# A change to a kernel

A Trainium2 kernel in raw Bass. Each change is traced through the code before it is run; then its result is given, and at the end why.

## The inputs

From the reference program:

~~~python
kernel_name = 'mk_xattn_seq_d2_seqx_r8_737aa5'
~~~

The reference program's inputs, by name, type and shape:

~~~text
x: float32 [16, 128, 256]
ctx_2048: float32 [16, 128, 256]
mask_Bx1xSxS2_ff0: float32 [16, 1, 128, 128]
L0_xattn_Wq: float32 [256, 256]
L0_xattn_bq: float32 [256]
L0_xattn_Wk: float32 [256, 64]
L0_xattn_bk: float32 [64]
L0_xattn_Wv: float32 [256, 64]
L0_xattn_bv: float32 [64]
L0_xattn_Wo: float32 [256, 256]
L0_xattn_bo: float32 [256]
L0_xattn_gamma: float32 [256]
L0_xattn_beta: float32 [256]
L1_xattn_Wq: float32 [256, 256]
L1_xattn_bq: float32 [256]
L1_xattn_Wk: float32 [256, 64]
L1_xattn_bk: float32 [64]
L1_xattn_Wv: float32 [256, 64]
L1_xattn_bv: float32 [64]
L1_xattn_Wo: float32 [256, 256]
L1_xattn_bo: float32 [256]
L1_xattn_gamma: float32 [256]
L1_xattn_beta: float32 [256]
~~~

## The kernel

This version passes the check below.

~~~python
from contextlib import ExitStack
import concourse.bass as bass
import numpy as np
from concourse import mybir
F32 = mybir.dt.float32
BF16 = mybir.dt.bfloat16
I32 = mybir.dt.int32
ALU = mybir.AluOpType
ACT = mybir.ActivationFunctionType
AX = mybir.AxisListType
P = 128
LAYERS, BATCH, L, S, D = 2, 16, 128, 128, 256
HEADS, KV, HD = 32, 8, 8
GROUP = HEADS // KV
KT = D // P
UNITS = LAYERS * BATCH
PARTS = 3
TERM_ROWS = PARTS * HD * PARTS
MAX_ROW = TERM_ROWS
STACK_ROWS = MAX_ROW + PARTS
RING, KEY_RING, PARTS_RING = 4, 3, 8
STORES = 4
STRIPS, PAIR = 4, 2
STRIP = 32
V_COLS = PAIR * (STRIPS * STRIP + HD)
KVD = KV * HD
SCALE = float(HD) ** -0.5
EPS = 1e-6
TWO_ONES = float(np.array([0x3F803F80], np.uint32).view(np.float32)[0])
CONTEXT_LOADS = (((0, 1), None), ((1, 2), None), ((2, 5), None), ((5, 8), None), ((8, 11), 0), ((11, 16), 1))
X_T_LOADS = (((0, 1), None), ((1, 2), None), ((2, 4), None), ((4, 8), 1), ((8, 12), 4), ((12, 16), 7))
X_LOADS = (((0, 2), 1), ((2, 5), 2), ((5, 8), 4), ((8, 12), 6), ((12, 16), 9))
ROWS_PHASE, W_O_PHASE, LATER_W_PHASE = 0, 2, 10
K_SLOT, V_SLOT = 3, 5
KV_PLAN = {0: ((2, 2, 2), (3, 4, 4), (4, 6, 6)), 1: ((5, 2, 2), (6, 4, 4), (7, 6, 6)),
           2: ((8, 2, 2), (9, 4, 4), (10, 6, 6))}
K_PLAN = {(t, slot): b for t, plan in KV_PLAN.items() for b, slot, _ in plan}
V_PLAN = {(t, slot): b for t, plan in KV_PLAN.items() for b, _, slot in plan}
for n, late in enumerate(range(11, BATCH)):
    K_PLAN[4 + 2 * n, K_SLOT] = late
    V_PLAN[5 + 2 * n, V_SLOT] = late
O_BANK_PHASES = 2
CLEARED = (0, 4, 8, 12, 16)
CLEAR_STEPS = 1 + LAYERS * PAIR
LAST_PHASE = UNITS + 4
def live(u):
    return 0 <= u < UNITS
def first_layer(u):
    return 0 <= u < BATCH
def need(engine, sem, count):
    if count > 0:
        engine.wait_ge(sem, count)
def group_of(loads, b):
    return next(n for n, ((low, high), _) in enumerate(loads) if low <= b < high)
def q_reads(u):
    return max(4 * u - 2, 0)
def keys_of(t):
    return [K_PLAN[t, slot] for slot in range(KV) if (t, slot) in K_PLAN]
def projected(plan, t, slot):
    return 2 + sum((at, s) < (t, slot) for at, s in plan)
def cross_attention(nc, x, x_t, c_t, mask, w_q, w_kv, w_o, b_q, b_k, b_v, rows, out):
    with ExitStack() as ctx:
        def sb(name, shape, dt):
            return ctx.enter_context(nc.sbuf_tensor(name, shape, dt))
        def sem(name):
            return ctx.enter_context(nc.semaphore(name))
        q_scratch = nc.dram_tensor("q_scratch", (UNITS, PARTS, P, KT * L), BF16).ap()
        k_scratch = nc.dram_tensor("k_scratch", (BATCH, PARTS, LAYERS, HD, KV * S), BF16).ap()
        x_sb = sb("x_sb", [P, BATCH, D], F32)
        xT_sb = sb("xT_sb", [P, BATCH, KT, L], F32)
        cT_sb = sb("cT_sb", [P, BATCH, KT, S], F32)
        mask_sb = sb("mask_sb", [P, BATCH, S], F32)
        wq_sb = sb("wq_sb", [P, LAYERS, KT, D], F32)
        wkv_sb = sb("wkv_sb", [P, KT, 2, LAYERS * KVD], F32)
        wo_sb = sb("wo_sb", [P, LAYERS, KT, D], F32)
        bq_sb = sb("bq_sb", [P, LAYERS, KT], F32)
        bq_scaled = sb("bq_scaled", [P, LAYERS, KT], F32)
        bk_sb = sb("bk_sb", [LAYERS * KVD, 1], F32)
        bv_sb = sb("bv_sb", [P, LAYERS, KVD], F32)
        rows_sb = sb("rows_sb", [P, LAYERS, 3, D], F32)
        identf = sb("identf", [P, P], F32)
        qT = sb("qT", [P, 2, KT * L], F32)
        kT = sb("kT", [P, KEY_RING, S], F32)
        q_rest = sb("q_rest", [P, KT * L], F32)
        k_rest = sb("k_rest", [P, S], F32)
        head_q_rest = sb("head_q_rest", [P, L], F32)
        head_k_rest = sb("head_k_rest", [P, S], F32)
        q_parts = sb("q_parts", [P, 2, PARTS, KT * L], BF16)
        k_parts = sb("k_parts", [P, PARTS_RING, PARTS, S], BF16)
        q_stack = sb("q_stack", [P, RING, HEADS, L], BF16)
        k_stack = sb("k_stack", [P, RING, KV, S], BF16)
        row_max = sb("row_max", [P, 2, HEADS], F32)
        max_neg = sb("max_neg", [PARTS * HEADS, L], F32)
        max_rest = sb("max_rest", [HEADS, L], F32)
        max_parts = sb("max_parts", [PARTS * HEADS, 2, L], BF16)
        v_ones = sb("v_ones", [P, LAYERS, BATCH, V_COLS], F32)
        probs = sb("probs", [P, 2, KV, GROUP * L], F32)
        oT_sb = sb("oT_sb", [P, GROUP * L], F32)
        recip = sb("recip", [P, 16, PAIR], F32)
        attn = sb("attn", [P, D], F32)
        attnT = sb("attnT", [P, KT, L], F32)
        x_bo = sb("x_bo", [P, 2, D], F32)
        z = sb("z", [P, D], F32)
        stats = sb("stats", [P, 6], F32)
        mean_var = sb("mean_var", [P, 2], F32)
        var_eps = sb("var_eps", [P, 1], F32)
        minus_half = sb("minus_half", [P, 1], F32)
        rstd = sb("rstd", [P, 1], F32)
        normed = sb("normed", [P, D], F32)
        scaled = sb("scaled", [P, D], F32)
        mask_top = sb("mask_top", [P, 2], F32)
        mask_any = sb("mask_any", [P, 2], F32)
        mask_most = sb("mask_most", [P, 1], F32)
        no_mask_flag = sb("no_mask_flag", [P, 1], I32)
        def bank(name):
            return ctx.enter_context(nc.psum_tensor(name, [P, 512], F32))
        s_bank = [bank("s_bank0"), bank("s_bank1")]
        t_bank = [bank("t_bank0"), bank("t_bank1")]
        oT_bank = bank("oT_bank")
        o_bank = bank("o_bank")
        qk_bank = bank("qk_bank")
        misc_bank = bank("misc_bank")
        weights_loaded = sem("weights_loaded")
        kv_weights_loaded = sem("kv_weights_loaded")
        biases_loaded = sem("biases_loaded")
        bv_loaded = sem("bv_loaded")
        rows_loaded = sem("rows_loaded")
        wo_loaded = sem("wo_loaded")
        later_weights_loaded = sem("later_weights_loaded")
        context_loaded = [sem(f"context_loaded{n}") for n in range(len(CONTEXT_LOADS))]
        x_t_loaded = [sem(f"x_t_loaded{n}") for n in range(len(X_T_LOADS))]
        x_loaded = [sem(f"x_loaded{n}") for n in range(len(X_LOADS))]
        mask_loaded = [sem("mask_loaded0"), sem("mask_loaded1")]
        ident_step = sem("ident_step")
        k_padded = sem("k_padded")
        v_padded = sem("v_padded")
        v_padded_later = sem("v_padded_later")
        bias_scaled = sem("bias_scaled")
        mask_step = sem("mask_step")
        mask_reduced = sem("mask_reduced")
        flag_ready = sem("flag_ready")
        q_projected = sem("q_projected")
        k_projected = sem("k_projected")
        v_projected = sem("v_projected")
        q_read = sem("q_read")
        k_read = sem("k_read")
        v_ready = sem("v_ready")
        head_q_split = sem("head_q_split")
        head_k_split = sem("head_k_split")
        q_split = sem("q_split")
        k_split = sem("k_split")
        q_stored = [sem("q_stored0"), sem("q_stored1")]
        k_stored = [sem(f"k_stored{n}") for n in range(STORES)]
        q_loaded = sem("q_loaded")
        k_loaded = sem("k_loaded")
        scores_ready = sem("scores_ready")
        max_done = sem("max_done")
        maxT_ready = sem("maxT_ready")
        max_negated = sem("max_negated")
        max_split = sem("max_split")
        max_loaded = sem("max_loaded")
        scoresT_ready = sem("scoresT_ready")
        exp_done = sem("exp_done")
        oT_ready = sem("oT_ready")
        oT_copied = sem("oT_copied")
        o_ready = sem("o_ready")
        recip_done = sem("recip_done")
        o_normed = sem("o_normed")
        attnT_ready = sem("attnT_ready")
        attnT_copied = sem("attnT_copied")
        proj_ready = sem("proj_ready")
        x_bo_ready = sem("x_bo_ready")
        norm_step = sem("norm_step")
        rstd_step = sem("rstd_step")
        affine_step = sem("affine_step")
        yT_ready = sem("yT_ready")
        yT_copied = sem("yT_copied")
        y_left = sem("y_left")
        NORM_STEPS = 4
        SPLIT_STEPS = 3
        MAX_STEPS = 4
        def wait_k_split(engine, b):
            if b == 0:
                engine.wait_ge(head_k_split, SPLIT_STEPS)
            else:
                engine.wait_ge(k_split, SPLIT_STEPS * b)
        block = ctx.enter_context(nc.Block())
        @block.sync
        def _(sp):
            def load_context(n):
                (low, high), _ = CONTEXT_LOADS[n]
                sp.dma_start(cT_sb[:, low:high], c_t.rearrange("p (b k) l -> p b k l", b=BATCH)[:, low:high]
                             ).then_inc(context_loaded[n], 16)
            def load_x_t(n):
                (low, high), _ = X_T_LOADS[n]
                sp.dma_start(xT_sb[:, low:high], x_t.rearrange("p (b k) l -> p b k l", b=BATCH)[:, low:high]
                             ).then_inc(x_t_loaded[n], 16)
            def load_x(n):
                (low, high), _ = X_LOADS[n]
                sp.dma_start(x_sb[:, low:high], x[low:high].rearrange("b l d -> l b d")).then_inc(x_loaded[n], 16)
            def store_q(u):
                if u == 0:
                    sp.wait_ge(head_q_split, 2 + SPLIT_STEPS)
                sp.wait_ge(q_split, SPLIT_STEPS * (u + 1))
                sp.dma_start(q_scratch[u].rearrange("a p n -> p a n"), q_parts[:, u % 2]).then_inc(q_stored[u % 2], 16)
            def store_k(b):
                wait_k_split(sp, b)
                need(sp, k_stored[b % STORES], 16 * (b // STORES))
                sp.dma_start(k_scratch[b].rearrange("c a d (h s) -> (a d h) c s", h=KV), k_parts[:, b % PARTS_RING]
                             ).then_inc(k_stored[b % STORES], 16)
            def load_q(u):
                need(sp, scoresT_ready, KV * (u - RING + 1))
                sp.wait_ge(q_stored[u % 2], 16 * (u // 2 + 1))
                need(sp, q_loaded, 16 * u)
                sp.dma_start(q_stack[0:TERM_ROWS, u % RING].rearrange("p h l -> p (h l)"),
                             q_scratch[u].rearrange("a (d h) n -> (a d) (h n)", d=HD).unsqueeze(1)
                             .broadcast_to([PARTS * HD, PARTS, HEADS * L])).then_inc(q_loaded, 16)
            def load_k(u):
                b, layer = u % BATCH, u // BATCH
                if layer == 0:
                    sp.wait_ge(k_stored[b % STORES], 16 * (b // STORES + 1))
                if u == 0:
                    sp.wait_ge(k_padded, 1)
                need(sp, k_loaded, 16 * PARTS * u)
                for part in range(PARTS):
                    sp.dma_start(k_stack[part * HD * PARTS:(part + 1) * HD * PARTS, u % RING].rearrange("p h s -> p (h s)"),
                                 k_scratch[b, :, layer].rearrange("c d n -> d c n")).then_inc(k_loaded, 16)
            def load_max(u):
                sp.wait_ge(max_split, MAX_STEPS * (u + 1))
                need(sp, max_loaded, 16 * u)
                sp.dma_start(q_stack[MAX_ROW:STACK_ROWS, u % RING],
                             max_parts[:, u % 2].rearrange("p (o l) -> p o l", o=1)).then_inc(max_loaded, 16)
            def head():
                sp.dma_start(wq_sb[:, 0], w_q[0].rearrange("(k p) n -> p k n", p=P)).then_inc(weights_loaded, 16)
                load_x_t(0)
                sp.dma_start(wkv_sb[:].rearrange("p k a n -> p k (a n)"),
                             w_kv.rearrange("(k p) n -> p k n", p=P)).then_inc(kv_weights_loaded, 16)
                load_context(0)
                load_x_t(1)
                load_context(1)
                sp.dma_start(bv_sb[:].rearrange("p a n -> p (a n)"), b_v.partition_broadcast(P)).then_inc(bv_loaded, 16)
                store_q(0)
                store_k(0)
                load_q(0)
                load_k(0)
                load_context(2)
                load_x_t(2)
                store_q(1)
                store_k(1)
                load_context(3)
            def phase(t):
                if live(t + 1):
                    load_q(t + 1)
                    load_k(t + 1)
                for b in keys_of(t - 1):
                    if b != t + 1:
                        store_k(b)
                for n, (_, at) in enumerate(CONTEXT_LOADS):
                    if at == t:
                        load_context(n)
                u = t - 5
                if live(u) and not first_layer(u):
                    sp.wait_ge(affine_step, 2 * (u + 1))
                    sp.dma_start(out[u - BATCH], x_sb[:, u - BATCH]).then_inc(y_left, 16)
                if live(t - 1):
                    load_max(t - 1)
                for n, (_, at) in enumerate(X_T_LOADS):
                    if at == t:
                        load_x_t(n)
                if t == ROWS_PHASE:
                    sp.dma_start(rows_sb[:].rearrange("p a r n -> p (a r n)"),
                                 rows.partition_broadcast(P)).then_inc(rows_loaded, 16)
                for n, (_, at) in enumerate(X_LOADS):
                    if at == t:
                        load_x(n)
                if t == W_O_PHASE:
                    sp.dma_start(wo_sb[:, 0], w_o[0].rearrange("(k p) n -> p k n", p=P)).then_inc(wo_loaded, 16)
                if t == LATER_W_PHASE:
                    sp.dma_start(wq_sb[:, 1], w_q[1].rearrange("(k p) n -> p k n", p=P)).then_inc(later_weights_loaded, 16)
                    sp.dma_start(wo_sb[:, 1], w_o[1].rearrange("(k p) n -> p k n", p=P)).then_inc(later_weights_loaded, 16)
                if live(t + 2):
                    store_q(t + 2)
                for b in keys_of(t):
                    if b == t + 2:
                        store_k(b)
            head()
            for t in range(LAST_PHASE + 1):
                phase(t)
            sp.wait_ge(y_left, 16 * BATCH)
            for n in range(STORES):
                sp.wait_ge(k_stored[n], 16 * BATCH // STORES)
            for n in range(2):
                sp.wait_ge(q_stored[n], 16 * UNITS // 2)
        @block.gpsimd
        def _(pool):
            def split(f, rest, parts, step, done):
                need(pool, step, done)
                nc.gpsimd.tensor_tensor(rest, f, parts[0], ALU.subtract).then_inc(step, 1)
                nc.gpsimd.tensor_tensor(parts[1], f, parts[0], ALU.subtract).then_inc(step, 1)
                pool.wait_ge(step, done + 2)
                nc.gpsimd.tensor_tensor(parts[2], rest, parts[1], ALU.subtract).then_inc(step, 1)
            def split_q(u):
                pool.wait_ge(q_read, q_reads(u + 1))
                n = L if u == 0 else KT * L
                split(qT[:, u % 2, 0:n], q_rest[:, 0:n], [q_parts[:, u % 2, a, 0:n] for a in range(PARTS)],
                      q_split, SPLIT_STEPS * u)
            def split_k(b):
                pool.wait_ge(k_read, 2 * (b + 1))
                split(kT[:, b % KEY_RING], k_rest[:], [k_parts[:, b % PARTS_RING, a] for a in range(PARTS)],
                      k_split, SPLIT_STEPS * (b - 1))
            def split_max(u):
                parts, done = max_parts[:, u % 2], MAX_STEPS * u
                pool.wait_ge(max_negated, u + 1)
                need(pool, max_loaded, 16 * (u - 1))
                nc.gpsimd.tensor_copy(parts, max_neg[:]).then_inc(max_split, 1)
                pool.wait_ge(max_split, done + 1)
                nc.gpsimd.tensor_tensor(max_rest[:], max_neg[0:HEADS], parts[0:HEADS], ALU.subtract).then_inc(max_split, 1)
                pool.wait_ge(max_split, done + 2)
                nc.gpsimd.tensor_tensor(parts[0:2 * HEADS], max_neg[0:2 * HEADS], parts[0:2 * HEADS], ALU.subtract
                                        ).then_inc(max_split, 1)
                pool.wait_ge(max_split, done + 3)
                nc.gpsimd.tensor_tensor(parts[0:HEADS], max_rest[:], parts[0:HEADS], ALU.subtract).then_inc(max_split, 1)
            def add_bias(u):
                layer, b = u // BATCH, u % BATCH
                if u == 0:
                    pool.wait_ge(rows_loaded, 16)
                if layer == 0:
                    pool.wait_ge(x_loaded[group_of(X_LOADS, b)], 16)
                else:
                    pool.wait_ge(affine_step, 2 * (b + 1))
                need(pool, norm_step, NORM_STEPS * (u - 2) + 1)
                nc.gpsimd.tensor_tensor(x_bo[:, u % 2], x_sb[:, b], rows_sb[:, layer, 0], ALU.add).then_inc(x_bo_ready, 1)
            def inverse_deviation(u):
                pool.wait_ge(norm_step, NORM_STEPS * u + 3)
                nc.gpsimd.tensor_scalar(var_eps[:], mean_var[:, 1:2], EPS, None, ALU.add).then_inc(rstd_step, 1)
                pool.wait_ge(rstd_step, 2 * u + 1)
                nc.gpsimd.tensor_tensor(rstd[:], var_eps[:], minus_half[:], ALU.pow).then_inc(rstd_step, 1)
            def affine(u):
                layer, b = u // BATCH, u % BATCH
                pool.wait_ge(norm_step, NORM_STEPS * (u + 1))
                nc.gpsimd.tensor_tensor(scaled[:], normed[:], rows_sb[:, layer, 1], ALU.mult).then_inc(affine_step, 1)
                pool.wait_ge(affine_step, 2 * u + 1)
                pool.wait_ge(x_bo_ready, u + 1)
                nc.gpsimd.tensor_tensor(x_sb[:, b], scaled[:], rows_sb[:, layer, 2], ALU.add).then_inc(affine_step, 1)
            def clear_values(n):
                low, high = CLEARED[n + 1:n + 3]
                nc.gpsimd.memset(v_ones[:, :, low:high], 0.0).then_inc(v_padded_later, 1)
                pool.wait_ge(v_padded_later, n * CLEAR_STEPS + 1)
                for layer in range(LAYERS):
                    for a in range(PAIR):
                        first = a * STRIPS * STRIP + PAIR * HD + a
                        nc.gpsimd.memset(v_ones[:, layer, low:high, first:first + 3 * STRIP + 1:STRIP], 1.0
                                         ).then_inc(v_padded_later, 1)
            def head():
                nc.gpsimd.memset(identf[:], 0.0).then_inc(ident_step, 1)
                nc.gpsimd.memset(minus_half[:], -0.5)
                pool.wait_ge(ident_step, 1)
                nc.gpsimd.affine_select(out=identf[:], in_=identf[:], compare_op=ALU.not_equal, fill=1.0, base=0,
                                        pattern=[[-1, P]], channel_multiplier=1).then_inc(ident_step, 1)
                clear_values(0)
                clear_values(1)
                split_q(0)
                pool.wait_ge(mask_step, 2)
                nc.gpsimd.partition_all_reduce(mask_any[:], mask_top[:], P, bass.bass_isa.ReduceOp.max
                                               ).then_inc(mask_reduced, 1)
                split_q(1)
                split_k(1)
                clear_values(2)
            def phase(t):
                if live(t - 5):
                    affine(t - 5)
                if live(t - 1):
                    split_max(t - 1)
                if live(t - 4):
                    inverse_deviation(t - 4)
                if live(t - 3):
                    add_bias(t - 3)
                if live(t + 2):
                    split_q(t + 2)
                for slot in range(KV):
                    if (t, slot) in K_PLAN:
                        split_k(K_PLAN[t, slot])
            head()
            for t in range(LAST_PHASE + 1):
                phase(t)
        @block.scalar
        def _(act):
            def exp(u, kv):
                act.wait_ge(scoresT_ready, KV * u + kv + 1)
                if kv == 0:
                    need(act, oT_ready, u - 1)
                nc.scalar.activation(probs[:, u % 2, kv], t_bank[kv % 2][:], ACT.Exp).then_inc(exp_done, 1)
            def read_q(u, k, bank):
                layer = u // BATCH
                act.wait_ge(q_projected, 1 if u == 0 else 2 * (u + 1))
                if k == 0 and u >= 2:
                    act.wait_ge(q_split, SPLIT_STEPS * (u - 1))
                    act.wait_ge(q_stored[u % 2], 16 * (u // 2))
                    if u == 2:
                        act.wait_ge(head_q_split, 2 + SPLIT_STEPS)
                for q in (qT[:, u % 2, k * L:(k + 1) * L], q_parts[:, u % 2, 0, k * L:(k + 1) * L]):
                    nc.scalar.activation(q, bank[:, k * L:(k + 1) * L], ACT.Identity,
                                         bias=bq_scaled[:, layer, k:k + 1], scale=SCALE).then_inc(q_read, 1)
            def read_k(b, source):
                act.wait_ge(k_projected, b + 1)
                if b >= KEY_RING:
                    wait_k_split(act, b - KEY_RING)
                if b >= PARTS_RING:
                    act.wait_ge(k_stored[b % STORES], 16 * ((b - PARTS_RING) // STORES + 1))
                for k in (kT[:, b % KEY_RING], k_parts[:, b % PARTS_RING, 0]):
                    nc.scalar.activation(k, source[:, 0:S], ACT.Identity, bias=bk_sb[:, 0:1]).then_inc(k_read, 1)
            def copy_oT(u):
                act.wait_ge(oT_ready, u + 1)
                need(act, o_ready, u)
                nc.scalar.activation(oT_sb[:], oT_bank[:], ACT.Copy).then_inc(oT_copied, 1)
            def copy_attnT(u):
                act.wait_ge(attnT_ready, u + 1)
                need(act, proj_ready, u)
                nc.scalar.activation(attnT[:], o_bank[:, 0:D].rearrange("p (k l) -> p k l", k=KT),
                                     ACT.Copy).then_inc(attnT_copied, 1)
            def copy_yT(u):
                act.wait_ge(yT_ready, u + 1)
                nc.scalar.activation(xT_sb[:, u], qk_bank[:, 0:D].rearrange("p (k l) -> p k l", k=KT),
                                     ACT.Copy).then_inc(yT_copied, 1)
            def head():
                act.dma_start(bq_sb[:], b_q).then_inc(biases_loaded, 16)
                act.dma_start(bk_sb[:], b_k).then_inc(biases_loaded, 16)
                act.wait_ge(biases_loaded, 32)
                nc.scalar.activation(bq_scaled[:], bq_sb[:], ACT.Copy, scale=SCALE).then_inc(bias_scaled, 1)
                for n in range(2):
                    low, high = n * BATCH // 2, (n + 1) * BATCH // 2
                    act.dma_start(mask_sb[:, low:high], mask[low:high].rearrange("b o l s -> l (b o) s")
                                  ).then_inc(mask_loaded[n], 16)
                act.wait_ge(bias_scaled, 1)
                read_q(0, 0, t_bank[0])
                read_k(0, qk_bank)
                read_q(1, 0, o_bank)
                read_q(1, 1, o_bank)
                read_k(1, oT_bank)
            def phase(t):
                def slot(kv):
                    if live(t - 2):
                        exp(t - 2, kv)
                    if kv == 1 and first_layer(t - 6):
                        copy_yT(t - 6)
                    if kv == 2 and live(t - 3):
                        copy_oT(t - 3)
                    if kv in (4, 5) and live(t + 2):
                        read_q(t + 2, kv - 4, qk_bank)
                    if kv == 6 and live(t - 3):
                        copy_attnT(t - 3)
                    if t <= O_BANK_PHASES:
                        if (t, kv) in K_PLAN:
                            read_k(K_PLAN[t, kv], o_bank)
                    elif kv == KV - 1 and (t, K_SLOT) in K_PLAN:
                        read_k(K_PLAN[t, K_SLOT], misc_bank)
                for kv in range(KV):
                    slot(kv)
            head()
            for t in range(LAST_PHASE + 1):
                phase(t)
        @block.vector
        def _(dve):
            def maximum(u, kv):
                dve.wait_ge(scores_ready, KV * u + kv + 1)
                if kv == 0:
                    need(dve, maxT_ready, u - 1)
                nc.vector.tensor_reduce(row_max[:, u % 2, GROUP * kv:GROUP * (kv + 1)],
                                        s_bank[kv % 2][:].rearrange("p (g s) -> p g s", g=GROUP),
                                        AX.X, ALU.max).then_inc(max_done, 1)
            def negate_max(u):
                dve.wait_ge(maxT_ready, u + 1)
                need(dve, max_split, MAX_STEPS * u)
                nc.vector.tensor_scalar(max_neg[:], misc_bank[0:PARTS * HEADS, 0:L], -1.0, None,
                                        ALU.mult).then_inc(max_negated, 1)
            def normalise(u):
                o = o_bank[:].rearrange("p (n c) -> p n c", c=STRIP)
                dve.wait_ge(o_ready, u + 1)
                nc.vector.reciprocal(recip[:], o[:, :, PAIR * HD:PAIR * (HD + 1)]).then_inc(recip_done, 1)
                dve.wait_ge(recip_done, u + 1)
                need(dve, attnT_ready, u)
                nc.vector.tensor_tensor(attn[:].rearrange("p (n a d) -> p n a d", a=PAIR, d=HD),
                                        o[:, :, 0:PAIR * HD].rearrange("p n (a d) -> p n a d", a=PAIR),
                                        recip[:].unsqueeze(3).broadcast_to([P, 16, PAIR, HD]),
                                        ALU.mult).then_inc(o_normed, 1)
            def add_input(u):
                dve.wait_ge(proj_ready, u + 1)
                dve.wait_ge(x_bo_ready, u + 1)
                need(dve, norm_step, NORM_STEPS * u)
                nc.vector.tensor_tensor(z[:], o_bank[:, 0:D], x_bo[:, u % 2], ALU.add).then_inc(norm_step, 1)
            def moments(u):
                done = NORM_STEPS * u
                dve.wait_ge(norm_step, done + 1)
                nc.vector.bn_stats(stats[:], z[:]).then_inc(norm_step, 1)
                dve.wait_ge(norm_step, done + 2)
                nc.vector.bn_aggr(mean_var[:], stats[:]).then_inc(norm_step, 1)
            def standardise(u):
                dve.wait_ge(rstd_step, 2 * (u + 1))
                need(dve, affine_step, 2 * u - 1)
                nc.vector.tensor_scalar(normed[:], z[:], mean_var[:, 0:1], rstd[:, 0:1],
                                        ALU.subtract, ALU.mult).then_inc(norm_step, 1)
            def values(b, source):
                dve.wait_ge(v_projected, b + 1)
                for n in range(3):
                    if b == CLEARED[n + 1]:
                        dve.wait_ge(v_padded_later, (n + 1) * CLEAR_STEPS)
                for layer in range(LAYERS):
                    to = v_ones[:, layer, b].rearrange("p (a x) -> p a x", a=PAIR)[:, :, 0:STRIPS * STRIP]
                    nc.vector.tensor_tensor(
                        to.rearrange("p a (j c) -> p a j c", c=STRIP)[:, :, :, 0:HD],
                        source[:, layer * KVD:(layer + 1) * KVD].rearrange("p (a j d) -> p a j d", a=PAIR, d=HD),
                        bv_sb[:, layer].rearrange("p (a j d) -> p a j d", a=PAIR, d=HD),
                        ALU.add).then_inc(v_ready, 1)
            def clear_values():
                nc.vector.memset(v_ones[:, :, CLEARED[0]:CLEARED[1]], 0.0).then_inc(v_padded, 1)
                dve.wait_ge(v_padded, 1)
                for layer in range(LAYERS):
                    for a in range(PAIR):
                        first = a * STRIPS * STRIP + PAIR * HD + a
                        nc.vector.memset(v_ones[:, layer, CLEARED[0]:CLEARED[1], first:first + 3 * STRIP + 1:STRIP], 1.0
                                         ).then_inc(v_padded, 1)
            def head_query():
                q = qT[:, 0, L:2 * L]
                parts = [q_parts[:, 0, a, L:2 * L] for a in range(PARTS)]
                dve.wait_ge(bias_scaled, 1)
                dve.wait_ge(q_projected, 2)
                nc.vector.tensor_scalar(q, t_bank[1][:, L:2 * L], SCALE, bq_scaled[:, 0, 1:2],
                                        ALU.mult, ALU.add).then_inc(head_q_split, 1)
                dve.wait_ge(head_q_split, 1)
                nc.vector.tensor_copy(parts[0], q).then_inc(head_q_split, 1)
                dve.wait_ge(head_q_split, 2)
                nc.vector.tensor_tensor(head_q_rest[:], q, parts[0], ALU.subtract).then_inc(head_q_split, 1)
                nc.vector.tensor_tensor(parts[1], q, parts[0], ALU.subtract).then_inc(head_q_split, 1)
                dve.wait_ge(head_q_split, 4)
                nc.vector.tensor_tensor(parts[2], head_q_rest[:], parts[1], ALU.subtract).then_inc(head_q_split, 1)
            def head_key():
                parts = [k_parts[:, 0, a] for a in range(PARTS)]
                dve.wait_ge(k_read, 2)
                nc.vector.tensor_tensor(head_k_rest[:], kT[:, 0], parts[0], ALU.subtract).then_inc(head_k_split, 1)
                nc.vector.tensor_tensor(parts[1], kT[:, 0], parts[0], ALU.subtract).then_inc(head_k_split, 1)
                dve.wait_ge(head_k_split, 2)
                nc.vector.tensor_tensor(parts[2], head_k_rest[:], parts[1], ALU.subtract).then_inc(head_k_split, 1)
            def head():
                nc.vector.memset(k_stack[64:96].rearrange("p r h l -> p (r h l)").bitcast(F32), TWO_ONES
                                 ).then_inc(k_padded, 1)
                clear_values()
                head_query()
                head_key()
                dve.wait_ge(bv_loaded, 16)
                dve.wait_ge(v_padded, CLEAR_STEPS)
                values(0, misc_bank)
                for n in range(2):
                    dve.wait_ge(mask_loaded[n], 16)
                    nc.vector.tensor_reduce(mask_top[:, n:n + 1], mask_sb[:, n * BATCH // 2:(n + 1) * BATCH // 2],
                                            AX.XY, ALU.max, apply_absolute_value=True).then_inc(mask_step, 1)
                values(1, s_bank[1])
                dve.wait_ge(mask_reduced, 1)
                nc.vector.tensor_tensor(mask_most[:], mask_any[:, 0:1], mask_any[:, 1:2], ALU.max).then_inc(mask_step, 1)
                dve.wait_ge(mask_step, 3)
                nc.vector.tensor_scalar(no_mask_flag[:], mask_most[:], 0.0, None, ALU.is_equal).then_inc(flag_ready, 1)
            def phase(t):
                def slot(kv):
                    if kv == 5 and live(t - 3):
                        normalise(t - 3)
                    if live(t):
                        maximum(t, kv)
                    if kv == 1 and live(t - 1):
                        negate_max(t - 1)
                    if kv == 1 and live(t - 4):
                        add_input(t - 4)
                    if kv == 2 and live(t - 4):
                        moments(t - 4)
                    if kv == 6 and live(t - 4):
                        standardise(t - 4)
                    if (t, kv - 1) in V_PLAN:
                        values(V_PLAN[t, kv - 1], misc_bank)
                for kv in range(KV):
                    slot(kv)
            head()
            for t in range(LAST_PHASE + 1):
                phase(t)
        @block.tensor
        def _(pe):
            def scores(u, kv, masked):
                n, r = KV * u + kv, u % RING
                if kv == 0:
                    pe.wait_ge(q_loaded, 16 * (u + 1))
                    pe.wait_ge(k_loaded, 16 * PARTS * (u + 1))
                if n == 1:
                    pe.wait_ge(v_ready, 2 * LAYERS)
                need(pe, max_done, n - 1)
                for g in range(GROUP):
                    mm = nc.tensor.matmul(s_bank[kv % 2][:, g * S:(g + 1) * S],
                                          q_stack[0:TERM_ROWS, r, GROUP * kv + g], k_stack[0:TERM_ROWS, r, kv],
                                          start=(g == 0), stop=(g == GROUP - 1 and not masked), skip_group_check=True)
                if masked:
                    mm = nc.tensor.matmul(s_bank[kv % 2][:].rearrange("p (g s) -> p g s", g=GROUP), identf[:],
                                          mask_sb[:, u % BATCH].unsqueeze(1).broadcast_to([P, GROUP, S]),
                                          start=False, stop=True, skip_group_check=True)
                mm.then_inc(scores_ready, 1)
            def scoresT(u, kv, masked):
                n, r = KV * u + kv, u % RING
                if kv == 0:
                    pe.wait_ge(max_loaded, 16 * (u + 1))
                need(pe, exp_done, n - 1)
                mm = nc.tensor.matmul(t_bank[kv % 2][:], k_stack[0:STACK_ROWS, r, kv],
                                      q_stack[0:STACK_ROWS, r, GROUP * kv:GROUP * (kv + 1)],
                                      start=True, stop=not masked)
                if masked:
                    mm = nc.tensor.matmul(t_bank[kv % 2][:].rearrange("p (g l) -> p g l", g=GROUP),
                                          mask_sb[:, u % BATCH], identf[:].unsqueeze(1).broadcast_to([P, GROUP, L]),
                                          start=False, stop=True)
                mm.then_inc(scoresT_ready, 1)
            def query(u, n, bank, first):
                layer, b = u // BATCH, u % BATCH
                for k in range(KT):
                    mm = nc.tensor.matmul(bank[:, n * L:(n + 1) * L], wq_sb[:, layer, k, n * P:(n + 1) * P],
                                          xT_sb[:, b, k], start=(first and k == 0), stop=(k == KT - 1),
                                          skip_group_check=True)
                mm.then_inc(q_projected, 1)
            def key(b, bank):
                for k in range(KT):
                    mm = nc.tensor.matmul(bank[:, 0:S], wkv_sb[:, k, 0], cT_sb[:, b, k],
                                          start=(k == 0), stop=(k == KT - 1))
                mm.then_inc(k_projected, 1)
            def value(b, bank):
                for k in range(KT):
                    mm = nc.tensor.matmul(bank[:, 0:LAYERS * KVD], cT_sb[:, b, k], wkv_sb[:, k, 1],
                                          start=(k == 0), stop=(k == KT - 1))
                mm.then_inc(v_projected, 1)
            def project_q(u, n):
                layer, b = u // BATCH, u % BATCH
                if n == 0:
                    if u > 2:
                        pe.wait_ge(q_read, q_reads(u))
                    need(pe, yT_copied, min(u - 7, BATCH))
                    if u == BATCH:
                        pe.wait_ge(later_weights_loaded, 32)
                    if layer == 0:
                        pe.wait_ge(x_t_loaded[group_of(X_T_LOADS, b)], 16)
                    else:
                        pe.wait_ge(yT_copied, b + 1)
                    if u == 2:
                        pe.wait_ge(k_read, 2)
                query(u, n, qk_bank, n == 0)
            def project_k(b, t):
                pe.wait_ge(context_loaded[group_of(CONTEXT_LOADS, b)], 16)
                pe.wait_ge(k_read, 2 * b)
                if t <= O_BANK_PHASES:
                    pe.wait_ge(q_read, q_reads(2))
                    key(b, o_bank)
                else:
                    pe.wait_ge(max_negated, t)
                    pe.wait_ge(v_ready, LAYERS * projected(V_PLAN, t, K_SLOT))
                    key(b, misc_bank)
            def project_v(b, t, slot):
                need(pe, max_negated, t)
                if t > O_BANK_PHASES:
                    pe.wait_ge(k_read, 2 * projected(K_PLAN, t, slot))
                pe.wait_ge(v_ready, LAYERS * b)
                value(b, misc_bank)
            def transpose_max(u):
                pe.wait_ge(max_done, KV * (u + 1))
                need(pe, max_negated, u)
                pe.wait_ge(k_read, 2 * projected(K_PLAN, u + 1, 0))
                pe.wait_ge(v_ready, LAYERS * projected(V_PLAN, u + 1, 0))
                for a in range(PARTS):
                    mm = nc.tensor.matmul(misc_bank[a * HEADS:(a + 1) * HEADS, 0:L], row_max[:, u % 2], identf[:],
                                          start=True, stop=True)
                mm.then_inc(maxT_ready, 1)
            def probs_v(u, a):
                pe.wait_ge(exp_done, KV * u + STRIPS * (a + 1))
                if a == 0:
                    need(pe, oT_copied, u)
                    if u == 0:
                        pe.wait_ge(k_read, 4)
                    if first_layer(u):
                        pe.wait_ge(v_ready, LAYERS * (u + 1))
                for j in range(STRIPS):
                    kv = a * STRIPS + j
                    mm = nc.tensor.matmul(oT_bank[STRIP * j:STRIP * (j + 1)],
                                          v_ones[:, u // BATCH, u % BATCH, kv * STRIP:(kv + 1) * STRIP],
                                          probs[:, u % 2, kv], start=(a == 0), stop=(a == PAIR - 1))
                if a == PAIR - 1:
                    mm.then_inc(oT_ready, 1)
            def transpose_o(u):
                pe.wait_ge(oT_copied, u + 1)
                need(pe, norm_step, NORM_STEPS * (u - 1) + 1)
                pe.wait_ge(k_read, 2 * projected(K_PLAN, O_BANK_PHASES + 1, 0))
                for g in range(GROUP):
                    mm = nc.tensor.transpose(o_bank[:, g * P:(g + 1) * P], oT_sb[:, g * L:(g + 1) * L], identf[:])
                mm.then_inc(o_ready, 1)
            def transpose_attn(u):
                pe.wait_ge(o_normed, u + 1)
                for k in range(KT):
                    mm = nc.tensor.transpose(o_bank[:, k * L:(k + 1) * L], attn[:, k * P:(k + 1) * P], identf[:])
                mm.then_inc(attnT_ready, 1)
            def project_out(u):
                pe.wait_ge(attnT_copied, u + 1)
                if u == 0:
                    pe.wait_ge(wo_loaded, 16)
                for k in range(KT):
                    mm = nc.tensor.matmul(o_bank[:, 0:D], attnT[:, k], wo_sb[:, u // BATCH, k],
                                          start=(k == 0), stop=(k == KT - 1))
                mm.then_inc(proj_ready, 1)
            def transpose_y(u):
                pe.wait_ge(affine_step, 2 * (u + 1))
                pe.wait_ge(q_read, q_reads(u + 8))
                for k in range(KT):
                    mm = nc.tensor.transpose(qk_bank[:, k * L:(k + 1) * L], x_sb[:, u, k * P:(k + 1) * P], identf[:])
                mm.then_inc(yT_ready, 1)
            def head():
                pe.wait_ge(weights_loaded, 16)
                pe.wait_ge(x_t_loaded[0], 16)
                for n in range(KT):
                    query(0, n, t_bank[n], True)
                pe.wait_ge(kv_weights_loaded, 16)
                pe.wait_ge(context_loaded[0], 16)
                key(0, qk_bank)
                value(0, misc_bank)
                pe.wait_ge(x_t_loaded[1], 16)
                for n in range(KT):
                    query(1, n, o_bank, n == 0)
                pe.wait_ge(context_loaded[1], 16)
                key(1, oT_bank)
                value(1, s_bank[1])
            def phase(t, masked):
                def slot(kv):
                    if live(t):
                        scores(t, kv, masked)
                    if live(t - 2):
                        scoresT(t - 2, kv, masked)
                    if (t, kv) in K_PLAN:
                        project_k(K_PLAN[t, kv], t)
                    if (t, kv) in V_PLAN:
                        project_v(V_PLAN[t, kv], t, kv)
                slot(0)
                if first_layer(t - 6):
                    transpose_y(t - 6)
                if live(t - 4):
                    project_out(t - 4)
                slot(1)
                if live(t - 1):
                    transpose_max(t - 1)
                if live(t - 3):
                    probs_v(t - 3, 1)
                slot(2)
                if live(t + 2):
                    project_q(t + 2, 0)
                slot(3)
                if live(t + 2):
                    project_q(t + 2, 1)
                slot(4)
                if live(t - 3):
                    transpose_o(t - 3)
                slot(5)
                slot(6)
                if live(t - 2):
                    probs_v(t - 2, 0)
                if live(t - 3):
                    transpose_attn(t - 3)
                slot(7)
            head()
            pe.wait_ge(ident_step, 2)
            pe.wait_ge(flag_ready, 1)
            no_mask = pe.value_load(no_mask_flag[0:1, 0:1])
            with pe.If(no_mask):
                for t in range(LAST_PHASE + 1):
                    phase(t, False)
            with pe.Else():
                for t in range(LAST_PHASE + 1):
                    phase(t, True)
def kernel(**inputs):
    import concourse.bacc as bacc
    from concourse.bass_utils import run_bass_kernel_spmd
    def both(name):
        return [np.asarray(inputs[f"L{n}_xattn_{name}"]) for n in range(LAYERS)]
    q_order = np.arange(D).reshape(HEADS // 2, 2, HD).transpose(1, 2, 0).reshape(-1)
    k_order = np.arange(KVD).reshape(KV, HD).T.reshape(-1)
    o_order = np.arange(D).reshape(PAIR, STRIPS, GROUP, HD).transpose(2, 1, 0, 3).reshape(-1)
    x, context = np.asarray(inputs["x"]), np.asarray(inputs["ctx_2048"])
    def features_first(a):
        return a.reshape(BATCH, L, KT, P).transpose(3, 0, 2, 1).reshape(P, BATCH * KT, L)
    arrays = {
        "x": x,
        "x_t": features_first(x),
        "c_t": features_first(context),
        "mask": np.asarray(inputs["mask_Bx1xSxS2_ff0"]),
        "w_q": np.stack([w[:, q_order] for w in both("Wq")]),
        "w_kv": np.concatenate([w[:, k_order] for w in both("Wk")] + both("Wv"), axis=1),
        "w_o": np.stack([w[o_order] for w in both("Wo")]),
        "b_q": np.stack([b[q_order].reshape(KT, P) for b in both("bq")]).transpose(2, 0, 1),
        "b_k": np.concatenate([b[k_order] for b in both("bk")])[:, None],
        "b_v": np.concatenate(both("bv")),
        "rows": np.stack([np.concatenate(r) for r in zip(both("bo"), both("gamma"), both("beta"))]).reshape(-1),
    }
    nc = bacc.Bacc("TRN2", target_bir_lowering=False, num_devices=1)
    arrays = {name: np.ascontiguousarray(a) for name, a in arrays.items()}
    args = [nc.dram_tensor(name, a.shape, mybir.dt.from_np(a.dtype), kind="ExternalInput").ap()
            for name, a in arrays.items()]
    result = nc.dram_tensor("result", (BATCH, L, D), F32, kind="ExternalOutput").ap()
    cross_attention(nc, *args, result)
    done = run_bass_kernel_spmd(nc, [arrays], core_ids=[0])
    return done.results[0]["result"]
~~~

## The check

Each version is built for the chip and then run in the instruction-level simulator with its race detector on. The run must end, and the outputs must be finite and agree with the reference within bounds. A version can fail by a data race, a semaphore race, a deadlock, NaN or inf, wrong values, a read of memory that it has not written, or a refusal by the build. The simulator fills memory that was never written with NaN and refuses most reads of bytes that still belong to an earlier tile.

## Change 1, to the kernel above

~~~diff
--- before.py
+++ after.py
@@ -27,20 +27,19 @@
 SCALE = float(HD) ** -0.5
 EPS = 1e-6
 TWO_ONES = float(np.array([0x3F803F80], np.uint32).view(np.float32)[0])
-CONTEXT_LOADS = (((0, 1), None), ((1, 2), None), ((2, 5), None), ((5, 8), None), ((8, 11), 0), ((11, 16), 1))
+CONTEXT_LOADS = (((0, 1), None), ((1, 2), None), ((2, 4), None), ((4, 6), 0), ((6, 8), 1), ((8, 12), 2), ((12, 16), 5))
 X_T_LOADS = (((0, 1), None), ((1, 2), None), ((2, 4), None), ((4, 8), 1), ((8, 12), 4), ((12, 16), 7))
 X_LOADS = (((0, 2), 1), ((2, 5), 2), ((5, 8), 4), ((8, 12), 6), ((12, 16), 9))
 ROWS_PHASE, W_O_PHASE, LATER_W_PHASE = 0, 2, 10
-K_SLOT, V_SLOT = 3, 5
-KV_PLAN = {0: ((2, 2, 2), (3, 4, 4), (4, 6, 6)), 1: ((5, 2, 2), (6, 4, 4), (7, 6, 6)),
-           2: ((8, 2, 2), (9, 4, 4), (10, 6, 6))}
+K_SLOT, V_SLOT = 5, 3
+KV_PLAN = {t: ((2 * t + 2, 2, 2), (2 * t + 3, 5, 5)) for t in range(3)}
 K_PLAN = {(t, slot): b for t, plan in KV_PLAN.items() for b, slot, _ in plan}
 V_PLAN = {(t, slot): b for t, plan in KV_PLAN.items() for b, _, slot in plan}
-for n, late in enumerate(range(11, BATCH)):
-    K_PLAN[4 + 2 * n, K_SLOT] = late
-    V_PLAN[5 + 2 * n, V_SLOT] = late
+for n, late in enumerate(range(8, BATCH)):
+    K_PLAN[3 + 3 * (n // 2) + n % 2, K_SLOT] = late
+    V_PLAN[4 + 3 * (n // 2) + n % 2, V_SLOT] = late
 O_BANK_PHASES = 2
-CLEARED = (0, 4, 8, 12, 16)
+CLEARED = (0, 8, 12, 16)
 CLEAR_STEPS = 1 + LAYERS * PAIR
 LAST_PHASE = UNITS + 4
 def live(u):
@@ -247,7 +246,6 @@
                 load_x_t(2)
                 store_q(1)
                 store_k(1)
-                load_context(3)
             def phase(t):
                 if live(t + 1):
                     load_q(t + 1)
@@ -365,7 +363,6 @@
                                                ).then_inc(mask_reduced, 1)
                 split_q(1)
                 split_k(1)
-                clear_values(2)
             def phase(t):
                 if live(t - 5):
                     affine(t - 5)
@@ -501,7 +498,7 @@
                                         ALU.subtract, ALU.mult).then_inc(norm_step, 1)
             def values(b, source):
                 dve.wait_ge(v_projected, b + 1)
-                for n in range(3):
+                for n in range(2):
                     if b == CLEARED[n + 1]:
                         dve.wait_ge(v_padded_later, (n + 1) * CLEAR_STEPS)
                 for layer in range(LAYERS):
@@ -541,11 +538,11 @@
                 dve.wait_ge(head_k_split, 2)
                 nc.vector.tensor_tensor(parts[2], head_k_rest[:], parts[1], ALU.subtract).then_inc(head_k_split, 1)
             def head():
-                nc.vector.memset(k_stack[64:96].rearrange("p r h l -> p (r h l)").bitcast(F32), TWO_ONES
-                                 ).then_inc(k_padded, 1)
                 clear_values()
                 head_query()
                 head_key()
+                nc.vector.memset(k_stack[64:96].rearrange("p r h l -> p (r h l)").bitcast(F32), TWO_ONES
+                                 ).then_inc(k_padded, 1)
                 dve.wait_ge(bv_loaded, 16)
                 dve.wait_ge(v_padded, CLEAR_STEPS)
                 values(0, misc_bank)
~~~

### Trace

1. The diff, in order.
- `CONTEXT_LOADS`: seven groups, (0,1), (1,2), (2,4) in the head; (4,6) at phase 0, (6,8) at 1, (8,12) at 2, (12,16) at 5. One more `context_loaded` semaphore.
- `K_SLOT, V_SLOT = 5, 3`; `KV_PLAN` has two batches a phase, slots 2 and 5.
- Late plan: K of 8..15 at t = 3,4,6,7,9,10,12,13; V at t = 4,5,7,8,10,11,13,14. Touches `o_bank`, `misc_bank`, `kT`, `k_parts`.
- `CLEARED = (0, 8, 12, 16)`; Pool drops `clear_values(2)`; `values` loops `range(2)`.
- Sync head drops `load_context(3)`.
- The `k_stack` memset with `k_padded` moves behind `head_key()`.

2. Context loads. Head issues groups 0, 1, 2; phase 0 issues 3. Each group has its own semaphore with one 16 increment. PE needs b=2,3 at t=0 (group 2), b=4 at t=1 slot 2 (group 3, SP phase 0), b=6 at t=2 (group 4, SP phase 1), b=8 at t=3 slot 5 (group 5, SP phase 2), b=12 at t=9 (group 6, SP phase 5). `project_v` has no context wait, but the key of the same batch always precedes it on PE behind `context_loaded[group_of(...)]`. All 16 batches are covered.

3. Could SP reach a context load too late and form a cycle? SP phase 0 has before group 3 only `load_q(1)` and `load_k(1)`, fed by head work. SP phase 1 has before group 4 `store_k(3)`, needing `k_split` 9: key 3 at PE phase 0 slot 5, group 2. SP phase 2 has before group 5 `store_k(4)` and `store_k(5)`, needing PE phase 1 slot 5 only. PE phase 1 uses loads from SP phase 0. No edge runs backward.

4. Are key stores issued before `load_k`? Phase 0 end stores 2 (`b == t + 2`), phase 1 stores 3, phase 2 stores 4,5, phase 3 stores 6,7, phase 4 stores 8. `load_k(3)` sits in phase 2 and `load_k(4)` in phase 3, after their stores. Late: 12 is stored in phase 10, loaded in 11; 13 in 11, loaded in 12. Key 14 is made at t=12: at phase 12 end `b == t + 2` stores it, and phase 13 skips it through `b != t + 1`. Key 15 at t=13 is stored at phase 13 end and loaded in phase 14. Order of b is ascending, so `k_split` thresholds `SPLIT_STEPS * b` hold.

5. Rings. `read_k(7)` waits for split 4 (`k_split` 12), made in Pool phase 1. `read_k(8)` waits split 5 and `k_stored[0]` 16, the store of key 0. `read_k(12)` waits `k_stored[0]` 32, key 4. `read_k(15)` waits `k_stored[3]` 32, key 7. The stores of one semaphore are serialised by `need(sp, k_stored[b % STORES], 16 * (b // STORES))`, so no overlapping DMA can supply another's count, the hazard the Trainium skill's DMA page describes for a shared semaphore.

6. `o_bank` for t ≤ 2. Keys 2..7 each wait `k_read` ≥ 2b and `q_read` ≥ 6. Scalar reads at the same slot, 2 or 5, through `(t, kv) in K_PLAN`. `transpose_o(0)` at t=3 waits `k_read` 2·projected = 2·(2+6) = 16, through key 7. Closed.

7. `misc_bank`, early phases. At t=0 `project_v(2)` waits `v_ready` 4 and `project_v(3)` waits 6, met by DVE phase 0 kv 3. `transpose_max(0)` waits `v_ready` 2·4 = 8, the values(3) of DVE kv 6. At t=1 `project_v(4)` waits `max_negated` 1. At t=3 `transpose_max(2)` waits `v_ready` 16.

8. `misc_bank`, late phases: now K and V can share a phase, with V first. t=3 slot 5: `project_k(8)` waits `k_read` 16, `max_negated` 3, `v_ready` 2·8 = 16. Scalar reads at kv 7. t=4: `transpose_max(3)` waits `k_read` 2·9 = 18, so the key has left. Slot 3 `project_v(8)` waits `max_negated` 4, `k_read` 18, `v_ready` 16. Slot 5 `project_k(9)` waits `v_ready` 2·projected(V_PLAN,4,5) = 18, hence values(8). t=5: `transpose_max(4)` waits `k_read` 20; slot 3 `project_v(9)` repeats it. t=6: `transpose_max(5)` waits `v_ready` 20. At t=13, `project_v(14)` waits `k_read` 2·15 = 30 and `project_k(15)` waits `v_ready` 30; t=14 `project_v(15)` waits `k_read` 32. The bank always changes hands through a counted wait, as the Trainium skill's PSUM page requires between engines on one bank.

9. Does PE slot 5 at t=4 wait on something behind itself? values(8) is at DVE kv 4, after `maximum(4, 4)`, whose scores PE issued in slot 4. DVE's earlier kv 1 needs `maxT_ready`, `proj_ready` 1 and `x_bo_ready` 1: the first two come from PE before slot 2, the last from Pool phase 3. Scalar's kv 7 read of phase 3 stands behind `copy_attnT(0)`, whose transpose PE issues before slot 7. Pool phase 3 waits for that read only after `split_q(5)`. No loop.

10. Are values in time? `probs_v(u, 0)` waits `v_ready` 2(u+1) at phase u+2: u=8 in phase 10 with values(8) in phase 4; u=15 in phase 17 with values(15) in phase 14. Counts match ascending b.

11. `v_ones` clearing. DVE clears 0..7 and writes ones after `dve.wait_ge(v_padded, 1)`; values(0) waits `v_padded` 5. Pool n=0 clears `CLEARED[1:3]` = 8..11, n=1 clears 12..15; the wait for zeros is n·5+1. values(8) waits 5 and values(12) waits 10, the full count of two calls. Batches are disjoint between DVE and Pool. The removed call would have indexed a missing bound, and no waiter expects 15.

12. The `k_padded` memset. Its only consumer is `sp.wait_ge(k_padded, 1)` in `load_k(0)`, ahead of every DMA into `k_stack`; rows 64..95 over all four ring slots are filled first, so rows 72..74 hold ones. DVE reaches it after `head_key()`, which needs `k_read` 2: x, weights and context 0, all issued by SP before `load_k(0)`. `store_k(0)` needs `head_k_split` 3, before the memset. No cycle, and the DMA rows 64..71 are overwritten only after completion.

13. Weighing. No unsatisfied count, unordered access or unfilled byte was found. The riskiest new access is `project_k(9)` writing `misc_bank` in the phase where V of 8 was in it; `pe.wait_ge(v_ready, LAYERS * projected(V_PLAN, t, K_SLOT))` closes it at 18. The forecast is a pass.

Verdict before the run: it passes the check (chance of passing: 93 in 100).

### Result

The version passed the check. It also gave the right result on a Trainium2 chip.

## Why change 1 passed

A near version failed with a data race:

~~~text
RaceCondition: Serialization hazard (Pool instruction with Q7 core 4 writing SBUF partitions 64-79 then Pool instruction with Q7 core 0 writing SBUF partitions 64-79): the earlier instruction is Pool instruction #21 and engine Pool is only synchronized with Pool instructions through #20 when the current instruction issues; two Q7 cores both reading, or both writing, the same 16 SBUF partitions at the same time can corrupt data and hang the Pool engine (seen on trn2 hardware). Make the Pool engine wait for the earlier instruction's completion before it issues the current one.
Earlier instruction:
[cut]
~~~

From that version to this one:

~~~diff
--- before.py
+++ after.py
@@ -32,5 +32,5 @@
 X_LOADS = (((0, 2), 1), ((2, 5), 2), ((5, 8), 4), ((8, 12), 6), ((12, 16), 9))
 ROWS_PHASE, W_O_PHASE, LATER_W_PHASE = 0, 2, 10
-K_SLOT, V_SLOT = 3, 5
+K_SLOT, V_SLOT = 5, 3
 KV_PLAN = {t: ((2 * t + 2, 2, 2), (2 * t + 3, 5, 5)) for t in range(3)}
 K_PLAN = {(t, slot): b for t, plan in KV_PLAN.items() for b, slot, _ in plan}
@@ -359,6 +359,4 @@
                 clear_values(1)
                 split_q(0)
-                nc.gpsimd.memset(k_stack[64:96].rearrange("p r h l -> p (r h l)").bitcast(F32), TWO_ONES
-                                 ).then_inc(k_padded, 1)
                 pool.wait_ge(mask_step, 2)
                 nc.gpsimd.partition_all_reduce(mask_any[:], mask_top[:], P, bass.bass_isa.ReduceOp.max
@@ -544,4 +542,6 @@
                 head_query()
                 head_key()
+                nc.vector.memset(k_stack[64:96].rearrange("p r h l -> p (r h l)").bitcast(F32), TWO_ONES
+                                 ).then_inc(k_padded, 1)
                 dve.wait_ge(bv_loaded, 16)
                 dve.wait_ge(v_padded, CLEAR_STEPS)
~~~

The moved fill of `k_stack[64:96]` is where this could most easily have broken. It must finish before `load_k(0)`, and `sp.wait_ge(k_padded, 1)` keeps that order. It stands behind only `clear_values()`, `head_query()` and `head_key()`, none of which needs `load_k(0)`.

The near version issued the same fill as `nc.gpsimd.memset`, straight after `split_q(0)`. Its start partition is 64, so Q7 core 0 writes 64-79. The instruction in front has operands starting at 0, so core 4 writes 64-79. The message names exactly these cores and partitions. Its part shown here prints no operands, but the memset is the only Pool instruction whose operand starts at 64, so it is the later one. The instruction issued just before it is the last subtract of `split_q(0)`, into `parts[2]`. `pool.wait_ge(step, done + 2)` covers the two earlier subtracts, Pool does not wait for the third before it issues the memset, and that fits "only synchronized with Pool instructions through #20".

The deciding rule, two cores on the same 16 partitions, comes from the message. The Trainium skill's GPSIMD page adds that consecutive Pool instructions are no barrier between cores.

Here `nc.vector.memset` uses no Q7 core. Every remaining Pool compute operand starts at partition 0, so the core map is the same throughout. The slot hunk does not touch this fault.

The trace in hindsight. The forecast was right. Steps 8 and 12 decided it. Step 8's counts recount correctly: `project_k(9)` waits `v_ready` 2·9 = 18, `project_v(14)` waits `k_read` 30 and `project_v(15)` waits 32. Step 12 closes the moved memset with `k_padded`.



The trace did not compare start partitions of neighbouring Pool instructions, though a removed `clear_values(2)` altered those neighbours; all start at 0, so nothing was lost. The simulator pass settles, for the simulator, the cycle doubts of steps 3 and 9 and the bank hand-overs. The chip run gave the right result; that is one observation and does not prove every order. No step rested on left-out lines.

To carry over. When a fill of a partition slice moves between Pool and another engine, compare its start partition with the neighbouring Pool instructions: different starts can put different Q7 cores on the same 16 partitions, and where both read or both write them, the two instructions need a wait or an explicit drain between them. Then check that the fill's semaphore still precedes the first load into the buffer.
